# A change to a kernel

A Trainium2 kernel in raw Bass. Each change is traced through the code before it is run; then its result is given, and at the end why.

## The inputs

From the reference program:

~~~python
kernel_name = 'mk_xattn_ffn_d2_seqx_r4_1d46a8'
~~~

The reference program's inputs, by name, type and shape:

~~~text
x: float32 [2, 1024, 256]
ctx_1024: float32 [2, 77, 256]
fside_1x1xSxS2_0: float32 [1, 1, 1024, 77]
mask_BxSxS2_if1: int32 [2, 1024, 77]
L0_xattn_Wq: float32 [256, 256]
L0_xattn_Wk: float32 [256, 256]
L0_xattn_Wv: float32 [256, 256]
L0_xattn_Wo: float32 [256, 256]
L0_ffn_router_w: float32 [32, 256]
L0_ffn_router_bias: float32 [32]
L0_ffn_gate_w: float32 [32, 128, 256]
L0_ffn_up_w: float32 [32, 128, 256]
L0_ffn_down_w: float32 [32, 256, 128]
L0_ffn_sgate_w: float32 [512, 256]
L0_ffn_sup_w: float32 [512, 256]
L0_ffn_sdown_w: float32 [256, 512]
L1_xattn_Wq: float32 [256, 256]
L1_xattn_bq: float32 [256]
L1_xattn_Wk: float32 [256, 256]
L1_xattn_bk: float32 [256]
L1_xattn_Wv: float32 [256, 256]
L1_xattn_bv: float32 [256]
L1_xattn_Wo: float32 [256, 256]
L1_xattn_bo: float32 [256]
L1_ffn_gate_w: float32 [8, 256]
L1_ffn_gate_b: float32 [8]
L1_ffn_expert_bias: float32 [8]
L1_ffn_w1: float32 [8, 256, 1024]
L1_ffn_b1: float32 [8, 1024]
L1_ffn_w2: float32 [8, 1024, 256]
L1_ffn_b2: float32 [8, 256]
~~~

## The kernel

This version passes the check below. Parts that the changes do not touch are left out, as marked.

~~~python
from contextlib import ExitStack
import concourse.bass as bass
import numpy as np
from concourse import mybir
F32 = mybir.dt.float32
BF16 = mybir.dt.bfloat16
I32 = mybir.dt.int32
U32 = mybir.dt.uint32
ALU = mybir.AluOpType
ACT = mybir.ActivationFunctionType
AX = mybir.AxisListType
P = 128
B, S, D = 2, 1024, 256
# ... lines 14 to 19 stand in the diff
H, DH = 16, 16
HG = 4
NG = H // HG
# ... lines 23 to 25 left out
E0, TOPK, F0 = 32, 4, 128
FS = 512
EP = E0 // (NT // 2)
E1, F1 = 8, 1024
FC1 = F1 // P
JT = N // P
# ... lines 32 to 39 left out
def need(eng, sem, n):
    if not isinstance(n, int) or n > 0:
        eng.wait_ge(sem, n)
# ... lines 43 to 46 left out
def build(nc, A):
    ctx = ExitStack()
    with ctx:
# ... lines 50 to 53 left out
        def cut(region, at, shape, dt=F32):
            n = int(np.prod(shape))
            words = n if dt in (F32, I32, U32) else (n + 1) // 2
            v = region[:, at:at + words]
            if dt != F32:
                v = v.bitcast(dt)
            if len(shape) > 1:
                names = "abcd"[:len(shape)]
                v = v.rearrange(f"p ({' '.join(names)}) -> p {' '.join(names)}",
                                **dict(zip(names, shape)))
            return v, at + words
        v_rows = [nc.dram_tensor(f"v_rows{l}", (B, H * S2, DH), F32).ap() for l in range(2)]
        table_d = [nc.dram_tensor(f"table{l}", (P * (c + 1), 1), I32).ap() for l, c in enumerate((ROWS0, ROWS1))]
# ... lines 67 to 70 left out
        R2 = sb("R2", [P, E1 * FC1 * D])
        X = sb("X", [P, NT * D])
        U = sb("U", [P, 11600])
# ... lines 74 to 116 left out
        beside_b = o
# ... lines 118 to 143 left out
        tri = sb("tri", [P, P], BF16)
        ones16 = sb("ones16", [P, P], BF16)
        ones_row = sb("ones_row", [1, P])
        iota_e = sb("iota_e", [P, E0])
        part_id = sb("part_id", [P, 1])
        tok_id = sb("tok_id", [P, NT], I32)
# ... lines 150 to 171 left out
        lg = sb("lg", [P, E0])
        m8 = [sb(f"m8_{i}", [P, 8]) for i in range(2)]
# ... lines 174 to 182 stand in the diff
        rk = sb("rk", [P, NT * TOPK])[:, :]
        later = sb("later", [P, E0])[:, :]
        plan_cols = sb("plan_cols", [P, 3])
        past, tiles_past, tile_row = (plan_cols[:, i:i + 1] for i in range(3))
        slot = sb("slot", [P, NT * TOPK], I32)
        slot_cur = [sb(f"slot_cur{i}", [P, TOPK], I32) for i in range(2)]
        wgt = sb("wgt", [P, NT * TOPK])
        shift_of = sb("shift_of", [P, NT * TOPK])
        idx_all = sb("idx_all", [P, PLAN0], I32)
        cnt = sb("cnt", [P, E0], I32)
        cntf = sb("cntf", [P, E0])
        end = sb("end", [P, E0])
# ... lines 195 to 205 left out
        bank = [ctx.enter_context(nc.psum_tensor(f"bank{i}", [P, 512], F32)) for i in range(8)]
        phase_end = sem("phase_end")
        phases = [0]
        def phase_barrier(eng, k):
            eng.drain().then_inc(phase_end, 1)
            eng.wait_ge(phase_end, 5 * k)
# ... lines 212 to 229 left out
        table_init = sem("table_init")
# ... lines 231 to 239 left out
        AT, ATL = Sems("at"), [Sems(f"at{l}", gath=2) for l in range(2)]
        RT, RTL = Sems("rt", saved=2), [Sems("rt0", scat=2), Sems("rt1")]
# ... lines 242 to 245 left out
        def steps(eng, step, first, lo, hi, last, unroll):
            assert lo % unroll == 0 and (hi - lo) % unroll == 0
            for t in range(first, lo):
                place[0] = t % unroll
                step(t)
            with eng.Fori(0, (hi - lo) // unroll) as k:
                for u in range(unroll):
                    place[0] = u
                    step(unroll * k + (lo + u))
            for t in range(hi, last + 1):
                place[0] = t % unroll
                step(t)
# ... lines 258 to 264 stand in the diff
            steps(eng, step, -6, 4, PLAN0 - 8, TILES0 - 1, 4)
        def experts1_steps(eng, step):
            steps(eng, step, -5, 4, PLAN1 - 8, TILES1 - 1, 4)
        def load_expert(eng, regs, i, v, ne):
            eng.reg_load(regs[v], plan_e[0:1, bass.ds(i, 1)])
            return expert(eng, regs, v, ne)
        def load_experts(eng, regs, before, i, v):
            if v == 0:
                if not isinstance(i, int) or i > 0:
                    for a in range(2):
                        eng.reg_mov(before[a], regs[2 + a])
# ... lines 276 to 278 left out
        def wait_apart(eng, sem, n):
            eng.wait_ge(sem, n)
            if not isinstance(n, int):
                eng.sem_inc(waited_apart, 1)
        def on(t, j, tiles=NT):
            return not isinstance(t, int) or 0 <= t + j < tiles
# ... lines 285 to 297 left out
        def save_rows(sp, l, t, u):
            sp.wait_ge(RT["xn"], t + NT * l + 1)
            sp.dma_start(xn_d[l][bass.ds(t * P, P), :], xr[u][:, :]).then_inc(RT["saved"][u], 16)
        @block.sync
        def _(sp):
# ... lines 303 to 305 left out
            for name, dst in (("mask_k", mask_k), ("mask_v", mask_v), ("neg_half", neg_half), ("ident", ident),
                              ("iota_e", iota_e), ("part_id", part_id), ("tok_id", tok_id), ("skip_id", skip_id),
                              ("ones_row", ones_row)):
                sp.dma_start(dst[tuple(slice(None) for _ in dst.shape)], A[name]).then_inc(consts_in, 16)
# ... lines 310 to 315 left out
            sp.dma_start(table_d[0][0:ROWS0 * P].rearrange("(p c) a -> p (c a)", p=P), zeros).then_inc(table_init, 16)
            sp.dma_start(table_d[0][ROWS0 * P:].rearrange("c a -> a c"), zeros[0:1, 0:P]).then_inc(table_init, 16)
            sp.wait_ge(consts_in, 16 * 9)
            sp.dma_start(table_d[1][0:ROWS1 * P].rearrange("(p c) a -> p (c a)", p=P),
                         skip_id[:, :]).then_inc(table_init, 16)
            sp.dma_start(table_d[1][ROWS1 * P:].rearrange("c a -> a c"), skip_id[0:1, :]).then_inc(table_init, 16)
# ... lines 322 to 344 left out
            with sp.Fori(1, NT // 4) as k:
                for u in range(4):
                    t = 4 * k + u
                    sp.wait_ge(SH["xt_mm"], t - 3)
                    sp.dma_start(rows_in[u], xn_d[0][bass.ds(t * P, P), :]).then_inc(SH["rows"][u], 16)
            phase_barrier(sp, 2)
            def store(i):
                sp.wait_ge(EX[0]["y"], i + 1)
                sp.dma_start(y_d[bass.ds(i * P, P), :], y0[par(0, 4)]).then_inc(EX[0]["out"][par(0, 4)], 16)
# ... lines 354 to 357 left out
            with sp.Fori(0, E1) as e:
                save_rows(sp, 1, 2 * e, 0)
                sp.dma_start(w1_w[:, :, bass.ds(e, 1), :], A["w1"][:, :, bass.ds(e, 1), :]).then_inc(w1_in, 16)
                save_rows(sp, 1, 2 * e + 1, 1)
                sp.dma_start(w2_w[:, bass.ds(e, 1)], A["w2"][:, bass.ds(e, 1)]).then_inc(w2_in, 16)
# ... lines 363 to 367 left out
            sp.dma_start(x3_d.rearrange("(t p) d -> p t d", p=P), x).then_inc(RTL[1]["x_saved"], 16)
            sp.wait_ge(RTL[1]["x_saved"], 16)
            phase_barrier(sp, 5)
# ... lines 371 to 379 stand in the diff
                    pool.tensor_copy(tok_cur[u][:, :], tok_id[:, bass.ds(t, 1)]).then_inc(RL["cur"], 1)
                    pool.tensor_copy(slot_cur[u][:, :], slot[:, bass.ds(t * TOPK, TOPK)]).then_inc(RL["cur"], 1)
                    wait_apart(pool, RL["cur"], 2 * t + 2)
                    for j in range(TOPK):
                        pool.indirect_dma_start(
# ... lines 385 to 395 stand in the diff
            else:
                pool.wait_ge(RL["scattered"], 16 * NT)
            pool.wait_ge(RT["planned"], 8 * (l + 1))
            tiles = (PLAN0, PLAN1)[l]
            pool.indirect_dma_start(places[0:tiles, :], None, table_d[l].rearrange("(r p) a -> r (p a)", p=P),
                                    bass.IndirectOffsetOnAxis(plan_row[0:tiles, :], 0)).then_inc(RT["table"], 16)
        @block.gpsimd
        def _(pool):
            pool.memset(zeros, 0).then_inc(zeros_set, 1)
            pool.memset(qz[:, :, :, :], 0.0).then_inc(q_zero, 1)
            pool.memset(ones16[:, :], 1.0)
            tri_f = chosen[:, 0:2 * P // E0, :].rearrange("p t e -> p (t e)").bitcast(F32)
            pool.dma_start(tri_f, A["tri"]).then_inc(tri_in, 16)
            pool.wait_ge(tri_in, 16)
            nc.gpsimd.tensor_copy(tri[:, :], tri_f)
            def attention(l):
                T, TL = AT, ATL[l]
                def step(t):
                    n = t + NT * l
                    if on(t, -1):
                        pool.wait_ge(RT["ve"], n)
                        u = 2 + par(-1)
                        pool.tensor_tensor(rstd[:, u:u + 1], ve[:, u:u + 1], neg_half[:, :],
                                           ALU.pow).then_inc(RT["rstd"], 1)
                    if on(t, 3):
                        pool.wait_ge(T["ve"], n + 4)
                        u = par(3)
                        pool.tensor_tensor(rstd[:, u:u + 1], ve[:, u:u + 1], neg_half[:, :],
                                           ALU.pow).then_inc(T["rstd"], 1)
                    if l == 1 and on(t, 5):
                        u = par(5)
                        need(pool, TL["x_comb"], t + 4)
                        pool.tensor_copy(slot_cur[u][:, :], slot[:, bass.ds((t + 5) * TOPK, TOPK)]).then_inc(
                            TL["slots"], 1)
                        wait_apart(pool, TL["slots"], t + 6)
                        for j in range(TOPK):
                            pool.indirect_dma_start(
                                yg[:, u * TOPK + j, :], None, y_d,
                                bass.IndirectOffsetOnAxis(slot_cur[u][:, j:j + 1], 0)).then_inc(TL["gath"][u], 16)
                    if on(t, 2):
                        u = par(2)
                        pool.wait_ge(T["mx"], 2 * n + 6)
# ... lines 438 to 444 stand in the diff
            routing(pool, 0)
            phase_barrier(pool, 2)
            def rows_of_tile(i):
                u = par(0, 4)
                wait_apart(pool, EX[0]["idx"], i + 1)
                pool.indirect_dma_start(xg0[u], None, xn_d[0],
                                        bass.IndirectOffsetOnAxis(idx[u][:, :], 0)).then_inc(EX[0]["gath"][u], 16)
            steps(pool, rows_of_tile, 0, 0, PLAN0 - 4, TILES0 - 1, 4)
# ... lines 453 to 473 left out
            def step(s):
# ... lines 475 to 485 left out
        def _(act):
# ... lines 487 to 496 left out
            def attention(l):
                T, TL = AT, ATL[l]
# ... lines 499 to 502 left out
                def step(t):
# ... lines 504 to 507 left out
                    if on(t, 2):
                        act.wait_ge(T["xt_mm"], n + 3)
                        act.activation(xT[:, :, :].rearrange("p c n -> p (c n)"), bank[4][:, 0:D],
                                       ACT.Copy).then_inc(T["xt"], 1)
# ... lines 512 to 534 left out
                    if on(t, -1):
                        act.wait_ge(RT["xt_mm"], n)
                        act.activation(xrT[:, :, :].rearrange("p c n -> p (c n)"), bank[4][:, 0:D],
                                       ACT.Copy).then_inc(RT["xt"], 1)
# ... lines 539 to 547 left out
            act.activation(wgt[:, :], wgt[:, :], ACT.Exp).then_inc(RTL[0]["exp"], 1)
            def shared(t):
# ... lines 550 to 557 left out
                if on(t, 2):
                    act.wait_ge(SH["xt_mm"], t + 3)
                    act.activation(xT[:, :, :].rearrange("p c n -> p (c n)"), bank[4][:, 0:D],
                                   ACT.Copy).then_inc(SH["xt"], 1)
# ... lines 562 to 564 left out
            def experts0(s):
                u = par(0)
                if on(s, 3, TILES0):
                    act.wait_ge(X0["xt_mm"], s + 4)
                    act.activation(xgT0[(u + 1) % 2].rearrange("p c n -> p (c n)"), bank[(u + 1) % 2][:, 0:D],
                                   ACT.Copy).then_inc(X0["xt"], 1)
# ... lines 571 to 582 left out
            def experts1(s):
# ... lines 584 to 591 left out
                if on(s, 2, TILES1):
                    act.wait_ge(X1["xt_mm"], s + 3)
                    act.activation(xgT1[u].rearrange("p c n -> p (c n)"), bank[0][:, 0:D],
                                   ACT.Copy).then_inc(X1["xt"], 1)
# ... lines 596 to 600 left out
        def _(pe):
# ... lines 602 to 619 left out
            def attention(l):
# ... lines 621 to 632 left out
                def step(t):
                    n = t + NT * l
                    u = par(0)
# ... lines 636 to 641 stand in the diff
                        for c in range(KC):
                            mm = pe.matmul(bank[4][:, 0:ne], xrT[:, c, :], rw[l][:, c, :], start=(c == 0),
                                           stop=(c == KC - 1))
                        mm.then_inc(R["lg_mm"], 1)
# ... lines 646 to 653 left out
                    if on(t, 2):
                        v = par(2)
                        if on(t, -2):
                            pe.wait_ge(RT["lg"], n - 1)
# ... lines 658 to 667 left out
                    if on(t, 2):
                        pe.wait_ge(T["xt"], n + 3)
# ... lines 670 to 702 left out
                    if on(t, -1):
# ... lines 704 to 707 left out
                        elif on(t, -2):
                            pe.wait_ge(RT["lg"], n - 1)
# ... lines 710 to 718 left out
                attention_steps(pe, step)
            attention(0)
# ... lines 721 to 742 stand in the diff
                pe.wait_ge(RT["planned"], 8 * (l + 1))
                pe.transpose(bank[7][0:1, 0:tiles], tile_e[0:tiles, :], ident[0:tiles, 0:tiles]).then_inc(
                    RT["turned"], 1)
            def plan_places(l):
                RL, tiles = RTL[l], (PLAN0, PLAN1)[l]
# ... lines 748 to 751 left out
            def shared(t):
# ... lines 753 to 759 left out
                if on(t, 1):
                    pe.wait_ge(SH["xt"], t + 2)
# ... lines 762 to 771 left out
                if on(t, 2):
                    pe.wait_ge(SH["rows"][par(2, 4)], landed(t + 2, 4))
                    need(pe, SH["xt"], t + 2)
                    for c in range(KC):
                        mm = pe.transpose(bank[4][:, c * P:(c + 1) * P], rows_in[par(2, 4)][:, c * P:(c + 1) * P],
# ... lines 777 to 783 stand in the diff
                    plan_experts(0)
                if on(t, 0):
# ... lines 786 to 798 left out
            def experts0(s):
# ... lines 800 to 808 left out
                if on(s, 2, TILES0):
                    load_experts(pe, pe_experts, pe_before, s + 2, par(2, 4))
                    e = expert(pe, pe_experts, par(2, 4), E0)
                    pe.wait_ge(X0["xt"], s + 3)
# ... lines 813 to 822 left out
                if on(s, 0, TILES0):
                    same = par(2, 4) >= 2 or not on(s, 2, TILES0)
                    e = expert(pe, pe_experts, par(0, 4), E0) if same else expert(pe, pe_before, par(-2, 4), E0)
                    pe.wait_ge(X0["ht"], s + 1)
                    need(pe, X0["y"], s - 1)
                    pe.matmul(bank[6 + u][:, 0:D], hT0[u], down_w[:, bass.ds(e, 1), :].rearrange("p a n -> p (a n)"),
                              start=True, stop=True).then_inc(X0["dn_mm"], 1)
            experts0_steps(pe, experts0)
# ... lines 831 to 837 stand in the diff
            phase_barrier(pe, 5)
            X1 = EX[1]
            pe.wait_ge(w1_in, 16 * E1)
            pe.wait_ge(w2_in, 16 * E1)
            def experts1(s):
# ... lines 843 to 859 left out
                if on(s, 1, TILES1):
                    e = load_expert(pe, pe_experts, s + 1, par(1, 4), E1)
                    pe.wait_ge(X1["xt"], s + 2)
# ... lines 863 to 883 left out
        def _(dve):
            def tile_in_batch(t, j):
                return (t + j) % TB
            def column(dst, i, copied):
                dve.tensor_copy(dst[:, :], idx_all[:, bass.ds(i, 1)]).then_inc(copied, 1)
            def row_stats(R, u, t):
                dve.bn_stats(stat[:, u, :], x[:, bass.ds(t, 1), :].rearrange("p a n -> p (a n)")).then_inc(
# ... lines 891 to 894 left out
            def var_eps(R, n, u):
                dve.wait_ge(R["stats"], 2 * n + 2)
                dve.tensor_scalar(ve[:, u:u + 1], mv[:, u, 1:2], EPS, None, ALU.add).then_inc(R["ve"], 1)
            def layer_norm(R, dst, t, n, u):
                dve.wait_ge(R["rstd"], n + 1)
                dve.tensor_scalar(dst[:, :], x[:, bass.ds(t, 1), :].rearrange("p a n -> p (a n)"),
                                  mv[:, u, 0:1], rstd[:, u:u + 1], ALU.subtract, ALU.mult).then_inc(R["xn"], 1)
            def kv(l):
                K = KV
                if l == 1:
                    dve.memset(vf, 0.0).then_inc(K["vf_zero"], 1)
                    dve.wait_ge(attn_in[1], 16 * 6)
                    dve.tensor_scalar(bq4[:, :], bqk[:, 0, :], DH ** -0.5, None, ALU.mult).then_inc(K["bq"], 1)
                    for b in range(B):
                        dve.wait_ge(K["v_mm"], B * l + b + 1)
                        dve.tensor_tensor(v_sb[0:S2, b, :], bank[2 + b][0:S2, 0:D], bv_b[0:S2, :],
                                          ALU.add).then_inc(K["v_sb"], 1)
                dve.wait_ge(consts_in, 16 * 9)
                for m in range(KC):
# ... lines 914 to 916 left out
                    dve.tensor_scalar(k_sb, bank[m][:, 0:B * S2], bqk[:, 1, m:m + 1] if l else 0.0, None,
                                      ALU.add).then_inc(K["k_sb"], 1)
                    dve.wait_ge(K["k_sb"], KC * l + m + 1)
                    for b in range(B):
                        dve.tensor_tensor(kbd[l][:, b * KC + m],
                                          k_sb[:, b * S2:(b + 1) * S2].unsqueeze(1).to_broadcast([P, HG, S2]),
                                          mask_k[:, :].unsqueeze(2).to_broadcast([P, HG, S2]),
                                          ALU.mult).then_inc(K["k_bd"], 1)
            def values(l, lo, hi):
                K = KV
                dve.wait_ge(K["v_back"], 16 * 2 * B * (l + 1))
                for i in range(lo, hi):
                    c = i % PC
                    v4 = vbd[l][:, i, :].rearrange("p (j d) -> p j d", j=3)
                    dve.tensor_tensor(v4[:, :, 0:DH], vf[:, i:i + 1, :].to_broadcast([P, 3, DH]),
                                      mask_v[:, c, :].unsqueeze(2).to_broadcast([P, 3, DH]), ALU.mult)
                    dve.tensor_copy(v4[:, :, DH:DH + 1], mask_v[:, c, :].unsqueeze(2)).then_inc(K["v_bd"], 1)
            dve.memset(vf, 0.0).then_inc(KV["vf_zero"], 1)
            def attention(l):
                T, TL = AT, ATL[l]
                if l == 0:
                    dve.wait_ge(x_in, 16)
                if l == 1:
                    dve.wait_ge(bias_in[1], 16)
                    dve.wait_ge(route_in[1], 32)
# ... lines 942 to 947 stand in the diff
                    if j == 0:
                        dve.wait_ge(TL["gath"][u], landed(t, 2, TOPK))
                    else:
                        dve.wait_ge(TL["summing"], 3 * t + j)
                    dve.scalar_tensor_tensor(
                        out=xt_, in0=yg[:, u * TOPK + j, :], scalar=wgt[:, bass.ds(t * TOPK + j, 1)],
                        in1=xt_, op0=ALU.mult, op1=ALU.add).then_inc(
                            TL["x_comb"] if j == TOPK - 1 else TL["summing"], 1)
# ... lines 956 to 960 left out
                def step(t):
                    n = t + NT * l
                    ne, nk = (E0, E1)[l], (TOPK, 1)[l]
                    w, m = par(-2), n - 1
                    if l == 0 and isinstance(t, int) and t == -2:
# ... lines 966 to 968 left out
                    if l == 0 and isinstance(t, int) and t == -1:
                        values(0, 0, PC)
                    if l == 0 and isinstance(t, int) and t == 1:
# ... lines 972 to 977 stand in the diff
                    if on(t, 1):
                        maxima(n + 1, par(1), 1)
# ... lines 980 to 985 stand in the diff
                                          bank[7][:, 0:D], x[:, bass.ds(t - 1, 1), :].rearrange("p a n -> p (a n)"),
                                          ALU.add).then_inc(T["x"], 1)
                    if l == 1 and on(t, 3):
                        combine(t + 3, 2)
                    if on(t, -2):
                        wait_apart(dve, RT["mx"], m)
                        dve.max_index(i8[w][:, :], m8[w][:, :], lg[:, 0:ne]).then_inc(RT["ix"], 1)
# ... lines 993 to 997 left out
                    if on(t, 3):
                        if l == 1:
                            wait_apart(dve, TL["x_comb"], t + 4)
                        row_stats(T, par(3), t + 3)
                    if l == 0 and on(t, -2):
                        dve.tensor_scalar(wgt[:, bass.ds((t - 2) * TOPK, TOPK)], m8[w][:, 0:TOPK], m8[w][:, 0:1],
                                          None, ALU.subtract).then_inc(RT["below"], 1)
                    if on(t, -1):
# ... lines 1006 to 1014 stand in the diff
                        var_eps(T, n + 3, par(3))
                    if on(t, 0):
                        dve.wait_ge(T["pv_mm"], n + 1)
                        o3 = bank[7][:, 0:H * VC].rearrange("p (h d) -> p h d", h=H)
                        dve.reciprocal(rs[:, :].unsqueeze(2), o3[:, :, DH:DH + 1]).then_inc(T["rs"], 1)
                        dve.wait_ge(T["rs"], n + 1)
                        dve.tensor_tensor(o_sb[:, :].rearrange("p (h d) -> p h d", h=H), o3[:, :, 0:DH],
                                          rs[:, :].unsqueeze(2).to_broadcast([P, H, DH]),
                                          ALU.mult).then_inc(T["on"], 1)
                    if on(t, -1):
                        u = par(-1)
# ... lines 1026 to 1031 stand in the diff
                        layer_norm(T, xn[u], t + 3, n + 3, u)
                    if on(t, 2):
                        u = par(2)
                        if l == 0:
                            bt = bias[0][:, bass.ds(tile_in_batch(t, 2), 1), :]
                        else:
                            bt = bias[1][:, bass.ds(t + 2, 1), :]
                        s3 = sc[u].rearrange("p (h k) -> p h k", h=H)
                        for g in range(2):
                            dve.wait_ge(T["sc_mm"], 2 * n + 5 + g)
                            for a in range(2):
                                q = 2 * g + a
                                ins = dve.tensor_tensor(s3[:, HG * q:HG * q + HG, :],
                                                        bank[q][:, 0:HG * S2].rearrange("p (h k) -> p h k", h=HG),
                                                        bt.to_broadcast([P, HG, S2]), ALU.add)
# ... lines 1047 to 1052 left out
                        for j in range(2):
                            combine(t + 4, j)
                attention_steps(dve, step)
# ... lines 1056 to 1088 stand in the diff
                dve.wait_ge(RT["c_mm"], l + 1)
                dve.tensor_scalar(cnt[:, 0:ne], bank[7][:, 0:ne], float(P - 1), None, ALU.add).then_inc(planned, 1)
                dve.wait_ge(planned, 8 * l + 1)
                dve.tensor_scalar(cnt[:, 0:ne], cnt[:, 0:ne], P.bit_length() - 1, None,
                                  ALU.logical_shift_right).then_inc(planned, 1)
                dve.wait_ge(planned, 8 * l + 2)
                dve.tensor_copy(cntf[:, 0:ne], cnt[:, 0:ne]).then_inc(planned, 1)
                dve.wait_ge(planned, 8 * l + 3)
                dve.tensor_tensor_scan(end[:, 0:ne], cntf[:, 0:ne], cntf[:, 0:ne], 0.0, ALU.add,
                                       ALU.bypass).then_inc(planned, 1)
                dve.wait_ge(planned, 8 * l + 4)
                dve.tensor_tensor(later[:, 0:ne], part_id[:, :].to_broadcast([P, ne]), end[:, 0:ne],
                                  ALU.is_ge).then_inc(planned, 1)
# ... lines 1102 to 1113 stand in the diff
                dve.tensor_scalar(plan_row[:, :], tile_row, float(rows), None, ALU.min).then_inc(planned, 1)
            def weights():
                w3 = wgt[:, :].rearrange("p (t j) -> p t j", t=NT)
                dve.wait_ge(RTL[0]["exp"], 1)
                dve.tensor_reduce(es, w3, AX.X, ALU.add).then_inc(RTL[0]["weighing"], 1)
                dve.wait_ge(RTL[0]["weighing"], 1)
                dve.reciprocal(er, es).then_inc(RTL[0]["weighing"], 1)
                dve.wait_ge(RTL[0]["weighing"], 2)
                dve.tensor_tensor(w3, w3, er.unsqueeze(2).to_broadcast([P, NT, TOPK]), ALU.mult)
            def plan_ends(l):
                RL, tiles = RTL[l], (PLAN0, PLAN1)[l]
                dve.wait_ge(RT["turned"], 2 * l + 1)
                dve.tensor_copy(plan_e[:, 0:tiles], bank[7][0:1, 0:tiles])
                dve.wait_ge(RT["table"], 16 * (l + 1))
# ... lines 1128 to 1134 stand in the diff
                    weights()
                if on(t, 0):
                    dve.wait_ge(SH["dn_mm"], t + 1)
                    xt_ = x[:, bass.ds(t, 1), :].rearrange("p a n -> p (a n)")
                    dve.tensor_tensor(xt_, bank[6][:, 0:D], xt_, ALU.add).then_inc(SH["x"], 1)
            def shared_hidden(t):
                u = par(1)
                if on(t, 1):
                    dve.wait_ge(SH["th"], t + 2)
                    dve.scalar_tensor_tensor(out=hs[u], in0=th, scalar=1.0, in1=bank[2 * u][:, :],
                                             op0=ALU.add, op1=ALU.mult).then_inc(SH["act"], 1)
                    dve.wait_ge(SH["act"], t + 2)
                    dve.wait_ge(SH["gu_mm"][1], t + 2)
                    dve.scalar_tensor_tensor(out=hs[u], in0=hs[u], scalar=0.5, in1=bank[2 * u + 1][:, :],
                                             op0=ALU.mult, op1=ALU.mult).then_inc(SH["h"], 1)
# ... lines 1150 to 1156 left out
            def rows_of_results():
                RL = RTL[0]
                dve.tensor_tensor(shift[:, :], end[:, :], cntf[:, :], ALU.subtract).then_inc(RL["shifting"], 2)
                dve.wait_ge(RL["shifting"], 2)
                dve.scalar_tensor_tensor(out=shift[:, :], in0=iota_e[:, :], scalar=float(-JT), in1=shift[:, :],
                                         op0=ALU.mult, op1=ALU.add).then_inc(RL["shifting"], 1)
                dve.tensor_tensor(picked, iota_e[:, :].unsqueeze(1).to_broadcast([P, NT * TOPK, E0]),
                                  ef[:, :].unsqueeze(2).to_broadcast([P, NT * TOPK, E0]),
                                  ALU.is_equal).then_inc(RL["shifting"], 1)
                dve.wait_ge(RL["shifting"], 4)
                dve.tensor_tensor(picked, picked, shift[:, :].unsqueeze(1).to_broadcast([P, NT * TOPK, E0]),
                                  ALU.mult).then_inc(RL["shifting"], 1)
                dve.wait_ge(RL["shifting"], 5)
                dve.tensor_reduce(shift_of[:, :], picked, AX.X, ALU.add).then_inc(RL["shifting"], 1)
                dve.wait_ge(RL["shifting"], 6)
                dve.scalar_tensor_tensor(out=slot[:, :], in0=shift_of[:, :], scalar=float(P), in1=slot[:, :],
                                         op0=ALU.mult, op1=ALU.add).then_inc(RL["shifting"], 1)
            def experts0(s):
# ... lines 1175 to 1177 left out
                if isinstance(s, int) and s == 0:
                    dve.wait_ge(bias_in[1], 16)
                    dve.tensor_scalar(bias[1], bias[1].bitcast(I32), 0.0, MASKED, ALU.is_equal,
                                      ALU.mult).then_inc(KV["mask"], 1)
# ... lines 1182 to 1186 left out
                if on(s, 2, TILES0):
                    dve.wait_ge(X0["th"], s + 3)
                    dve.scalar_tensor_tensor(out=t0_[u], in0=th0[u], scalar=1.0, in1=bank[2 + u][:, 0:F0],
                                             op0=ALU.add, op1=ALU.mult).then_inc(X0["act"], 1)
                    dve.wait_ge(X0["act"], s + 3)
                    dve.scalar_tensor_tensor(out=h0[u], in0=t0_[u], scalar=0.5, in1=bank[2 + u][:, F0:2 * F0],
                                             op0=ALU.mult, op1=ALU.mult).then_inc(X0["h"], 1)
# ... lines 1194 to 1196 left out
                    dve.tensor_copy(y0[par(0, 4)], bank[6 + u][:, 0:D]).then_inc(X0["y"], 1)
            experts0_steps(dve, experts0)
# ... lines 1199 to 1205 stand in the diff
            X1 = EX[1]
            dve.wait_ge(b12_in, 32)
            dve_experts = [dve.alloc_register(f"dve_expert{i}") for i in range(4)]
            def experts1(s):
# ... lines 1210 to 1217 left out
                if on(s, 1, TILES1):
                    e = load_expert(dve, dve_experts, s + 1, par(1, 4), E1)
                    for a in range(2):
                        dve.wait_ge(X1["h_mm"], 2 * s + a + 3)
                        dve.tensor_tensor(h1[v][:, a * 512:(a + 1) * 512], bank[1 + 2 * v + a][:, :],
                                          b1_b[:, bass.ds(e, 1), a * 512:(a + 1) * 512].rearrange("p a n -> p (a n)"),
                                          ALU.add).then_inc(X1["h"], 1)
                if on(s, 0, TILES1):
# ... lines 1226 to 1228 left out
                    dve.tensor_tensor(y1[u], bank[7][:, 0:D], b2_b[:, bass.ds(e, 1), :].rearrange("p a n -> p (a n)"),
                                      ALU.add).then_inc(X1["y"], 1)
                    dve.wait_ge(X1["y"], s + 1)
                    dve.wait_ge(X1["gath3"][u], landed(s, 2))
                    dve.tensor_tensor(y1[u], y1[u], x3g[u], ALU.add).then_inc(X1["y2"], 1)
            experts1_steps(dve, experts1)
            phase_barrier(dve, 6)
def constants():
    p = np.arange(P)
    f = P * np.arange(PC)[None, :] + p[:, None]
    return {
# ... lines 1240 to 1245 left out
        "iota_e": np.tile(np.arange(E0, dtype=np.float32), (P, 1)),
# ... lines 1247 to 1288 left out
~~~

## The check

Each version is built for the chip and then run in the instruction-level simulator with its race detector on. The run must end, and the outputs must be finite and agree with the reference within bounds. A version can fail by a data race, a semaphore race, a deadlock, NaN or inf, wrong values, a read of memory that it has not written, or a refusal by the build. The simulator fills memory that was never written with NaN and refuses most reads of bytes that still belong to an earlier tile.

## Change 1, to the kernel above

~~~diff
--- before.py
+++ after.py
@@ -14,6 +14,7 @@
 S2 = 77
 N = B * S
 NT = N // P
+RK = 64
 FIRST = 4
 TB = S // P
 KC = D // P
@@ -174,9 +175,13 @@
         i8 = [sb(f"i8_{i}", [P, 8], U32) for i in range(2)]
         ef = sb("ef", [P, NT * TOPK])
         at_r2 = E0 * D + KC * 2 * FS + FS // P * D
-        oh = [cut(R2, at_r2, (NT * TOPK, E0))[0], cut(U, beside_b, (NT, E1))[0]]
-        ohr = [cut(R2, at_r2 + NT * TOPK * E0, (NT * TOPK, E0))[0], cut(U, beside_b + NT * E1, (NT, E1))[0]]
+        oh = cut(R2, at_r2, (NT * TOPK, E0))[0]
+        ohr = cut(R2, at_r2 + NT * TOPK * E0, (NT * TOPK, E0))[0]
+        last16 = 11600 - 2 * E1
+        oh1 = [cut(U, last16 + i * E1 // 2, (E1,), BF16)[0] for i in range(2)]
+        ohr1 = cut(U, last16 + E1, (E1,))[0]
         chosen = sb("chosen", [P, NT, E0], BF16)
+        before1 = chosen[:, :, :].rearrange("p t e -> p (t e)")
         o = temp_at + 4 * FS
         es, o = cut(U, o, (NT,))
         er, o = cut(U, o, (NT,))
@@ -258,7 +263,7 @@
         def par(j, n=2):
             return (place[0] + j) % n
         def attention_steps(eng, step):
-            steps(eng, step, -5, 2, 10, NT + 1, 2)
+            steps(eng, step, -5, 4, 10, NT + 2, 2)
         def shared_steps(eng, step):
             steps(eng, step, -2, 4, NT - 4, NT - 1, 4)
         def experts0_steps(eng, step):
@@ -371,9 +376,9 @@
             phase_barrier(sp, 6)
         def routing(pool, l):
             RL = RTL[l]
-            pool.wait_ge(table_init, 64)
-            pool.wait_ge(RT["slot"], l + 1)
             if l == 0:
+                pool.wait_ge(table_init, 64)
+                pool.wait_ge(RT["slot"], 1)
                 def step(t):
                     u = par(0)
                     need(pool, RL["scat"][u], 16 * TOPK * (t // 2))
@@ -385,11 +390,6 @@
                             table_d[l], bass.IndirectOffsetOnAxis(slot_cur[u][:, j:j + 1], 0),
                             tok_cur[u][:, :], None).then_inc(RL["scat"][u], 16)
                 steps(pool, step, 0, 2, NT, NT - 1, 2)
-            else:
-                for t in range(NT):
-                    pool.indirect_dma_start(
-                        table_d[l], bass.IndirectOffsetOnAxis(slot[:, t:t + 1], 0),
-                        tok_id[:, t:t + 1], None).then_inc(RL["scattered"], 16)
             if l == 0:
                 for u in range(2):
                     pool.wait_ge(RL["scat"][u], 16 * TOPK * NT // 2)
@@ -438,7 +438,18 @@
                         s3 = sc[u].rearrange("p (h k) -> p h k", h=H)
                         pool.tensor_tensor(s3, s3, mx[u][:, :].unsqueeze(2).to_broadcast([P, H, S2]),
                                            ALU.subtract).then_inc(T["sub"], 1)
+                    if l == 1 and isinstance(t, int) and t > NT - 6:
+                        lo, hi = (min(3 * a, t - 3) for a in (t - NT + 5, t - NT + 6))
+                        for a in range(lo, hi):
+                            scatter(a)
+                def scatter(a):
+                    pool.wait_ge(TL["slot"], a + 1)
+                    pool.indirect_dma_start(
+                        table_d[1], bass.IndirectOffsetOnAxis(slot[:, a:a + 1], 0),
+                        tok_id[:, a:a + 1], None).then_inc(RTL[1]["scattered"], 16)
                 attention_steps(pool, step)
+                if l == 1:
+                    scatter(NT - 1)
             pool.wait_ge(consts_in, 16 * 9)
             attention(0)
             phase_barrier(pool, 1)
@@ -636,6 +647,17 @@
                     if on(t, 0):
                         pe.wait_ge(T["p"], n + 1)
                         transpose_p(n, u, 0)
+                    if l == 1 and on(t, -3):
+                        TL = ATL[1]
+                        if on(t, -2):
+                            pe.wait_ge(RT["xt"], n - 1)
+                        else:
+                            pe.wait_ge(RT["lg"], NT * (l + 1))
+                        pe.wait_ge(TL["chosen"], t - 2)
+                        pe.matmul(bank[4][:, RK:RK + E1], tri[:, :], oh1[par(-3)], start=True, stop=False)
+                        pe.wait_ge(TL["before"], t - 2)
+                        pe.matmul(bank[4][:, RK:RK + E1], ones16[:, :], before1[:, bass.ds((t - 3) * E1, E1)],
+                                  start=False, stop=True).then_inc(TL["rk_mm"], 1)
                     if on(t, -2):
                         R, ne = RT, (E0, E1)[l]
                         pe.wait_ge(R["xt"], n - 1)
@@ -721,22 +743,25 @@
             pe.wait_ge(AT["copied"], 2 * NT)
             kv(1)
             phase_barrier(pe, 1)
-            def ranks(l):
-                RL, ne = RTL[l], (E0, E1)[l]
-                dst = bank[7][:, 0:NT * ne].rearrange("p (t e) -> p t e", t=NT)
-                pe.wait_ge(RT["chosen"], l + 1)
-                pe.matmul(dst, tri[:, :], chosen[:, :, 0:ne], start=True, stop=True, skip_group_check=True)
+            def ranks():
+                dst = bank[7][:, :].rearrange("p (t e) -> p t e", t=NT)
+                pe.wait_ge(RT["chosen"], 1)
+                pe.matmul(dst, tri[:, :], chosen[:, :, :], start=True, stop=True, skip_group_check=True)
                 for t in range(NT - 1):
                     mm = pe.matmul(dst[:, t + 1:, :], ones16[:, :],
-                                   chosen[:, t:t + 1, 0:ne].to_broadcast([P, NT - 1 - t, ne]),
+                                   chosen[:, t:t + 1, :].to_broadcast([P, NT - 1 - t, E0]),
                                    start=False, stop=True, skip_group_check=True)
                 mm.then_inc(RT["rk_mm"], 1)
             def counts(l):
-                RL, ne = RTL[l], (E0, E1)[l]
-                pe.wait_ge(RT["ohr"], l + 1)
-                for t in range(NT):
-                    mm = pe.matmul(bank[7][:, 0:ne], ones16[:, :], chosen[:, t, 0:ne], start=(t == 0),
-                                   stop=(t == NT - 1))
+                if l == 0:
+                    pe.wait_ge(RT["ohr"], 1)
+                    for t in range(NT):
+                        mm = pe.matmul(bank[7][:, 0:E0], ones16[:, :], chosen[:, t, :], start=(t == 0),
+                                       stop=(t == NT - 1))
+                else:
+                    pe.wait_ge(ATL[1]["before"], NT + 1)
+                    mm = pe.matmul(bank[7][:, 0:E1], ones16[:, :], before1[:, NT * E1:(NT + 1) * E1], start=True,
+                                   stop=True)
                 mm.then_inc(RT["c_mm"], 1)
             def plan_experts(l):
                 RL, tiles = RTL[l], (PLAN0, PLAN1)[l]
@@ -777,7 +802,7 @@
                                           ident[:, :])
                     mm.then_inc(SH["xt_mm"], 1)
                 if isinstance(t, int) and t == -1:
-                    ranks(0)
+                    ranks()
                 if isinstance(t, int) and t == 0:
                     counts(0)
                 if isinstance(t, int) and t == 3:
@@ -831,7 +856,6 @@
             phase_barrier(pe, 3)
             attention(1)
             phase_barrier(pe, 4)
-            ranks(1)
             counts(1)
             plan_experts(1)
             plan_places(1)
@@ -942,6 +966,7 @@
                     dve.tensor_tensor(rb[1][:, 0, :], rb[1][:, 0, :], rb[1][:, 1, :], ALU.add).then_inc(
                         RTL[1]["bias"], 1)
                     dve.wait_ge(RTL[1]["bias"], 1)
+                    dve.memset(before1[:, 0:E1], 0.0).then_inc(TL["before"], 1)
                 def combine(t, j):
                     u = par(4) if j < 2 else par(3)
                     xt_ = x[:, bass.ds(t, 1), :].rearrange("p a n -> p (a n)")
@@ -972,6 +997,12 @@
                         values(0, PC, B * PC)
                     if l == 0 and isinstance(t, int) and t == FIRST - 4:
                         dve.wait_ge(x_rest_in, 16)
+                    if l == 1 and on(t, -3):
+                        if on(t, -2):
+                            dve.wait_ge(RT["lg_mm"], m)
+                        else:
+                            dve.wait_ge(TL["rk_mm"], t - 2)
+                        dve.tensor_tensor(ohr1, bank[4][:, RK:RK + E1], oh1[par(-3)], ALU.mult).then_inc(TL["ohr"], 1)
                     if on(t, -2):
                         dve.wait_ge(RT["lg_mm"], m)
                         dve.tensor_tensor(lg[:, 0:ne], bank[4][:, 0:ne], rb[l][:, 0, :], ALU.add).then_inc(RT["lg"], 1)
@@ -980,6 +1011,9 @@
                     if on(t, -2):
                         wait_apart(dve, RT["lg"], m)
                         dve.max(m8[w][:, :], lg[:, 0:ne]).then_inc(RT["mx"], 1)
+                    if l == 1 and on(t, -3):
+                        dve.wait_ge(TL["ohr"], t - 2)
+                        dve.tensor_reduce(rk[:, 0:1], ohr1, AX.X, ALU.add).then_inc(TL["rank"], 1)
                     if on(t, -1):
                         dve.wait_ge(T["wo_mm"], n)
                         dve.tensor_tensor(x[:, bass.ds(t - 1, 1), :].rearrange("p a n -> p (a n)"),
@@ -1006,9 +1040,18 @@
                         mean_var(RT, n - 1, 2 + par(-1))
                     if on(t, 3):
                         mean_var(T, n + 3, par(3))
+                    if l == 1 and on(t, -3):
+                        dve.wait_ge(TL["rank"], t - 2)
+                        dve.scalar_tensor_tensor(out=slot[:, bass.ds(t - 3, 1)], in0=ef[:, bass.ds(t - 3, 1)],
+                                                 scalar=float(N), in1=rk[:, 0:1], op0=ALU.mult,
+                                                 op1=ALU.add).then_inc(TL["slot"], 1)
                     if on(t, -2):
                         dve.wait_ge(RT["ix"], m)
                         dve.tensor_copy(ef[:, bass.ds((t - 2) * nk, nk)], i8[w][:, 0:nk]).then_inc(RT["ef"], 1)
+                    if l == 1 and on(t, -2):
+                        dve.wait_ge(RT["ef"], m)
+                        dve.tensor_tensor(oh1[w], iota_e[:, 0:E1], ef[:, bass.ds(t - 2, 1)].to_broadcast([P, E1]),
+                                          ALU.is_equal).then_inc(TL["chosen"], 1)
                     if on(t, -1):
                         var_eps(RT, n - 1, 2 + par(-1))
                     if on(t, 3):
@@ -1026,6 +1069,10 @@
                         need(dve, RT["xt_mm"], n - 2)
                         need(dve, RT["saved"][u], 16 * ((n - 1) // 2))
                         layer_norm(RT, xr[u], t - 1, n - 1, 2 + u)
+                    if l == 1 and on(t, -2):
+                        dve.wait_ge(TL["chosen"], t - 1)
+                        dve.tensor_tensor(before1[:, bass.ds((t - 1) * E1, E1)], before1[:, bass.ds((t - 2) * E1, E1)],
+                                          oh1[w], ALU.add).then_inc(TL["before"], 1)
                     if on(t, 3):
                         u = par(3)
                         need(dve, T["xt_mm"], n + 2)
@@ -1056,33 +1103,26 @@
             attention(0)
             kv(1)
             phase_barrier(dve, 1)
-            def route(l):
-                RL, ne, nk = RTL[l], (E0, E1)[l], (TOPK, 1)[l]
-                k_all = NT * nk
-                dve.wait_ge(RT["ef"], NT * (l + 1))
-                dve.tensor_tensor(oh[l], iota_e[:, 0:ne].unsqueeze(1).to_broadcast([P, k_all, ne]),
-                                  ef[:, 0:k_all].unsqueeze(2).to_broadcast([P, k_all, ne]),
+            def route():
+                k_all = NT * TOPK
+                dve.wait_ge(RT["ef"], NT)
+                dve.tensor_tensor(oh, iota_e[:, :].unsqueeze(1).to_broadcast([P, k_all, E0]),
+                                  ef[:, :].unsqueeze(2).to_broadcast([P, k_all, E0]),
                                   ALU.is_equal).then_inc(RT["routed"], 1)
-                dve.wait_ge(RT["routed"], 6 * l + 1)
+                dve.wait_ge(RT["routed"], 1)
                 with nc.allow_low_precision("zeros and ones, exact in bfloat16"):
-                    if nk == 1:
-                        dve.tensor_copy(chosen[:, :, 0:ne], oh[l]).then_inc(RT["chosen"], 1)
-                    else:
-                        dve.tensor_reduce(chosen[:, :, 0:ne], oh[l].rearrange("p (t j) e -> p t e j", t=NT), AX.X,
-                                          ALU.add).then_inc(RT["chosen"], 1)
-                dve.wait_ge(RT["rk_mm"], l + 1)
-                ranks = bank[7][:, 0:NT * ne].rearrange("p (t e) -> p t e", t=NT)
-                if nk == 1:
-                    dve.tensor_tensor(ohr[l], ranks, oh[l], ALU.mult).then_inc(RT["ohr"], 1)
-                else:
-                    dve.tensor_tensor(ohr[l].rearrange("p (t j) e -> p t j e", t=NT),
-                                      ranks.unsqueeze(2).to_broadcast([P, NT, nk, ne]),
-                                      oh[l].rearrange("p (t j) e -> p t j e", t=NT), ALU.mult).then_inc(RT["ohr"], 1)
-                dve.wait_ge(RT["ohr"], l + 1)
-                dve.tensor_reduce(rk[:, 0:k_all], ohr[l], AX.X, ALU.add).then_inc(RT["routed"], 1)
-                dve.wait_ge(RT["routed"], 6 * l + 2)
-                dve.scalar_tensor_tensor(out=slot[:, 0:k_all], in0=ef[:, 0:k_all], scalar=float(N),
-                                         in1=rk[:, 0:k_all], op0=ALU.mult, op1=ALU.add).then_inc(RT["slot"], 1)
+                    dve.tensor_reduce(chosen[:, :, :], oh.rearrange("p (t j) e -> p t e j", t=NT), AX.X,
+                                      ALU.add).then_inc(RT["chosen"], 1)
+                dve.wait_ge(RT["rk_mm"], 1)
+                dve.tensor_tensor(ohr.rearrange("p (t j) e -> p t j e", t=NT),
+                                  bank[7][:, :].rearrange("p (t e) -> p t e", t=NT).unsqueeze(2).to_broadcast(
+                                      [P, NT, TOPK, E0]),
+                                  oh.rearrange("p (t j) e -> p t j e", t=NT), ALU.mult).then_inc(RT["ohr"], 1)
+                dve.wait_ge(RT["ohr"], 1)
+                dve.tensor_reduce(rk, ohr, AX.X, ALU.add).then_inc(RT["routed"], 1)
+                dve.wait_ge(RT["routed"], 2)
+                dve.scalar_tensor_tensor(out=slot[:, :], in0=ef[:, :], scalar=float(N), in1=rk, op0=ALU.mult,
+                                         op1=ALU.add).then_inc(RT["slot"], 1)
             def plan(l, ne):
                 RL, rows, tiles = RTL[l], (ROWS0, ROWS1)[l], (PLAN0, PLAN1)[l]
                 planned = RT["planned"]
@@ -1102,12 +1142,12 @@
                 dve.wait_ge(planned, 8 * l + 5)
                 dve.tensor_reduce(past, later[:, 0:ne], AX.X, ALU.add).then_inc(RT["routed"], 1)
                 dve.tensor_tensor(later[:, 0:ne], later[:, 0:ne], cntf[:, 0:ne], ALU.mult).then_inc(RT["routed"], 1)
-                dve.wait_ge(RT["routed"], 6 * l + 4)
+                dve.wait_ge(RT["routed"], 4 * l + 4)
                 dve.tensor_reduce(tiles_past, later[:, 0:ne], AX.X, ALU.add).then_inc(RT["routed"], 1)
                 dve.tensor_scalar(tile_e[:, :], past, float(ne - 1), None, ALU.min).then_inc(planned, 1)
-                dve.wait_ge(RT["routed"], 6 * l + 5)
+                dve.wait_ge(RT["routed"], 4 * l + 5)
                 dve.tensor_tensor(tiles_past, part_id[:, :], tiles_past, ALU.subtract).then_inc(RT["routed"], 1)
-                dve.wait_ge(RT["routed"], 6 * (l + 1))
+                dve.wait_ge(RT["routed"], 4 * l + 6)
                 dve.scalar_tensor_tensor(out=tile_row, in0=past, scalar=float(JT),
                                          in1=tiles_past, op0=ALU.mult, op1=ALU.add).then_inc(planned, 1)
                 dve.wait_ge(planned, 8 * l + 7)
@@ -1128,7 +1168,7 @@
                 dve.tensor_copy(places_f[0:tiles, :], places[0:tiles, :]).then_inc(RT["places"], 1)
                 dve.wait_ge(RT["turned"], 2 * (l + 1))
                 dve.tensor_copy(idx_all[:, 0:tiles], bank[5][:, 0:tiles])
-            route(0)
+            route()
             def shared(t):
                 if isinstance(t, int) and t == 2:
                     plan(0, E0)
@@ -1199,7 +1239,6 @@
             phase_barrier(dve, 3)
             attention(1)
             phase_barrier(dve, 4)
-            route(1)
             plan(1, E1)
             plan_ends(1)
             phase_barrier(dve, 5)
~~~

### Trace

1. The hunks, in order.
 - `RK = 64` is a column offset in bank 4.
 - `oh`/`ohr` become layer-0 buffers in R2. `oh1`, `ohr1` sit in the last 16 words of U, and `before1` is a flat view of `chosen`.
 - `attention_steps` bounds go from -5, 2, 10, NT+1 to -5, 4, 10, NT+2.
 - `routing`: the waits on `table_init` and `RT["slot"]` are kept for l = 0 only, and the layer-1 scatter loop is removed.
 - Pool `attention` gains `scatter(a)` calls near the end, plus `scatter(NT - 1)`.
 - PE gains the rank matmuls into bank 4 columns 64 to 71.
 - PE `ranks` becomes layer 0 only; `counts(1)` uses one matmul over `before1`; the two `ranks` call sites change.
 - DVE gains the `before1` memset, `ohr`, `rank`, `slot`, `chosen` and `before` steps.
 - DVE `route` becomes layer 0 only; the `routed` counts change in `plan`; `route(1)` goes.

2. Buffer sizes. S = 1024 and B = 2 give N = 2048 and NT = 16. `last16` = 11600 - 16 = 11584. Each `oh1` takes 4 words (11584 and 11588), and `ohr1` takes 8 from 11592, ending exactly at 11600. `before1` needs 17 * 8 = 136 of 512 columns. All fit. What else lies at the top of U in attention is in left-out lines.

3. Loop bounds. `steps(eng, step, -5, 4, 10, 18, 2)`: 4 % 2 = 0 and 6 % 2 = 0. Python integers run -5..3, the Fori covers 4..9, and integers run again over 10..18. `on(t, -3)` is true for t = 3..18. Raising `lo` to 4 keeps the register loop, where `on` is always true, away from t = 2, where t - 3 would be -1. At t = 10, `on(t, 5)` would be 15, so the upper bound is sound too. This closes.

4. PE and DVE rank chain at t = 3. DVE's memset makes `before` 1. At t = 2 it raises `chosen` to 1 and then `before` to 2. PE at t = 3 waits `chosen` >= 1 and `before` >= 1, and reads block 0, which is the memset. At t = 10 it needs `chosen` >= 8 and `before` >= 8; block 7 was written by the add of step 8, the eighth increment counting the memset. At t = 18 it needs 16 and 16, and `chosen` reaches 16 at t = 17. The counts agree.

5. Can the `start=True` in bank 4 destroy another accumulation? The rank group is two consecutive matmuls on PE, and the router group starts afterwards with `start=(c == 0)`. The Trainium skill's PSUM page says `first_mm` clears the has_written bits of the bank, not its data, so finished columns keep their values. DVE reads the rank after `lg_mm` >= m, a later PE instruction; at t = 18 it waits `rk_mm` instead. PE's next bank-4 users wait `RT["lg"]`, which DVE increments after the `ohr1` multiply. Closed for the printed users.

6. Same-engine reads on DVE. The `ohr`, `rank` and `slot` steps each have a wait between producer and consumer. The `before` add at t reads the block its previous step wrote, with only a wait on `chosen` t - 1. That increment belongs to an instruction issued after the earlier add, and the skill's PSUM page calls the VectorE queue strict FIFO, so many instructions lie between and the wait covers the earlier add. This leaves slight doubt only.

7. `slot` overwritten in layer 1 while pool still reads layer-0 slots? Column c is written at step c + 3. Pool copies columns 4k..4k+3 at step k - 5, and DVE's `combine` waits for the gathers that follow. Column 15 belongs to k = 3, copied at t = -2 and written at t = 18. Ordered.

8. The scatter calls, by hand. The guard is `t > NT - 6`, that is t = 11..18, all integers. The code is `lo, hi = (min(3 * a, t - 3) for a in (t - NT + 5, t - NT + 6))`, so a takes t - 11 and t - 10, and both bounds use the same t - 3.
 - t = 11: min(0, 8) = 0, min(3, 8) = 3: scatters 0, 1, 2.
 - t = 12: 3 and 6: scatters 3, 4, 5.
 - t = 13: 6 and 9: scatters 6, 7, 8.
 - t = 14: min(9, 11) = 9, min(12, 11) = 11: scatters 9, 10.
 - t = 15: min(12, 12) = 12, min(15, 12) = 12: none.
 - t = 16: 13, 13: none.
 - t = 17: 14, 14: none.
 - t = 18: 15, 15: none.
 Then `scatter(NT - 1)` issues 15.

9. Does anything else issue 11 to 14? The old loop `for t in range(NT)` in `routing` is deleted, and `scatter` has no other printed caller. Hence 11 + 1 = 12 indirect DMAs, each `.then_inc(RTL[1]["scattered"], 16)`, total 192.

10. Who needs the rest? `routing` keeps `else: pool.wait_ge(RL["scattered"], 16 * NT)`, that is 256 on the same semaphore. The printed increments stop at 192, so Pool never passes. The call `routing(pool, 1)` is in left-out lines, but DVE's `plan_ends(1)` waits `RT["table"]` >= 32, and the printed increments of `RT["table"]` come once per `routing`. Without the Pool instruction after the stuck wait, `table` stays at 16, DVE stops there and the later barrier is never met.

11. Remaining places. `routed` in layer 0 gets 2 from `route` and then the plan's increments up to 6; layer 1 adds four, giving 8, 9 and 10 for its three waits `4 * l + 4`, `+5`, `+6`. `counts(1)` waits `before` >= 17: memset plus 16 adds, met. The dropped `table_init` wait was passed by Pool in layer 0 before any layer-1 scatter. The scatters that do run wait `slot` >= a + 1; at t = 14, a = 10 needs 11, produced by DVE at t = 13, so no cycle arises there.

12. Weighing. The rank pipeline's counts and bank use hold as printed, with minor doubt over hidden U and bank-4 users. The scatter range is certain on every schedule: tiles 11 to 14 are skipped, and Pool waits for 256 with 192 available. The forecast is that the run stops in layer-1 routing with Pool, then DVE and the others, waiting for ever.

Verdict before the run: it deadlocks (chance of passing: 3 in 100).

### Result

The version deadlocked.

~~~text
DeadlockException: Deadlock detected!
simulate(): machine quiescent with 9 timeline(s) still parked — deadlock:
  The program has branches, so an instruction said to be still to come may never run.
  Core 0: PL is stuck at I-955 (EventSemaphore, just before kernel.py:400): rt1_scattered (Sem163) is 192 and must be >= 256. Everything found on this core that adds to it has run; PL I-951 (DMACopy, kernel.py:447) is the last in program order.
  Core 0: DVE is stuck at I-9198 (TensorCopy, kernel.py:1168): rt_table (Sem152) is 16 and must be >= 32. PL I-958 (DMACopy, kernel.py:400) would add 16, but comes 2 instructions after I-955, where PL is stuck.
  Core 0: ACT is stuck at I-2004 (EventSemaphore, just before kernel.py:605): phase_end (Sem100) is 22 and must be >= 25. PL I-959 (Drain, just before kernel.py:471) would add 1, but comes 3 instructions after I-955, where PL is stuck; 7 more instructions would add to it.
  Core 0: SP is stuck at I-327 (Drain, just after kernel.py:373): phase_end (Sem100) is 22 and must be >= 25. PL I-959 (Drain, just before kernel.py:471) would add 1, but comes 3 instructions after I-955, where PL is stuck; 7 more instructions would add to it.
  Core 0: PE is stuck at I-5269 (Matmult, kernel.py:774): rt_places (Sem229) is 1 and must be >= 2. DVE I-9198 (TensorCopy, kernel.py:1168) would add 1, but DVE is stuck at i
~~~

## Trying a fix

Steps 8 to 10 found this: PL holds at rt1_scattered 192, must be >= 256, because tiles 11 to 14 get no scatter; DVE's rt_table 16 of 32 follows. Each call's lower bound must equal the previous call's upper bound, so its cap must be `t - 4`.

~~~diff
--- before.py
+++ after.py
@@ -440,5 +440,5 @@
                                            ALU.subtract).then_inc(T["sub"], 1)
                     if l == 1 and isinstance(t, int) and t > NT - 6:
-                        lo, hi = (min(3 * a, t - 3) for a in (t - NT + 5, t - NT + 6))
+                        lo, hi = (min(3 * (t - NT + 5 + a), t - 4 + a) for a in range(2))
                         for a in range(lo, hi):
                             scatter(a)
~~~

Steps 11 to 18 now scatter 0-2, 3-5, 6-8, 9-10, 11, 12, 13 and 14, and the final call issues 15: sixteen increments of 16 make 256. Tile 14 at step 18 needs `slot` >= 15, which DVE reaches at step 17, so no new cycle appears. The remaining risk is what the deadlock hid: layer-1 planning and the final values, and likely the unprinted users of the top of U. Chance of passing: 86 in 100.

The patched version passed the check.

The pass confirms that the sixteen scatters reach the count waited for and that the layer-1 planning behind the old stall ends with values in bounds; the patched version was not run on a chip. The patch cures the fault and gives up nothing: the scatters of tiles 0 to 14 run inside the attention steps, and that of tile 15 follows them, as the change already had it. No other printed line has the slip. The forecast's remark on the top of U is a guess at left-out lines, marked as likely.

## Why change 1 failed

The rule is in the code: the increments issued must reach the count waited for, and ranges cut from one list join only where each starts at the previous one's end. Before the change, `for t in range(NT)` in `routing` issued one scatter per tile, so its count matched `16 * NT` by construction. A chip would hang too (not run); the Trainium skill's page on debugging hangs lists unsatisfiable semaphore waits as a cause.

The trace in hindsight. Steps 8 to 10 decided it, and the message bears out their counts. Step 10 rested on the unprinted call `routing(pool, 1)`; the message confirms that Pool reached that wait. Steps 2 and 5 left hidden users of U and bank 4 open, and step 6 kept a slight doubt about the `before1` add. The patched version keeps those lines and passes, so the check raises nothing there; for the chip they stay unsettled.

To carry over. When a loop of DMAs is spread over pipeline steps with capped ranges, list the indices per step and check that each lower bound equals the previous step's upper bound, then compare total increments with the final wait.
